# Slab boundary of the two-chain decayed graph kernel: PE issue order reworked, copying of the sums divided between ScalarE and VectorE

A Trainium2 kernel in raw Bass, reviewed for correctness before it was run.

## The reference

~~~python
import numpy as np
import jax
import jax.numpy as jnp
def _softmax(x, axis=-1):
    return jax.nn.softmax(x, axis=axis)
def _gelu(x):
    return jax.nn.gelu(x, approximate=True)
def _silu(x):
    return jax.nn.silu(x)
def _sigmoid(x):
    return jax.nn.sigmoid(x)
def _layernorm(x, axis=-1, eps=1e-5):
    m = jnp.mean(x, axis=axis, keepdims=True)
    v = jnp.var(x, axis=axis, keepdims=True)
    return (x - m) / jnp.sqrt(v + eps)
def _scatter_add(tgt, idx, src, axis=0):
    return tgt.at[idx].add(src)
def _segment_sum(src, seg, n):
    return jax.ops.segment_sum(src, seg, n)
kernel_name = 'mk_adj_resnorm_d1_adj_64_16c427'
def setup_inputs(seed: int = 0):
    np.random.seed(seed)
    _w = jnp.asarray
    def _rec_inputs():
        import jax
        import jax.numpy as jnp
        _gk = jax.random.key(seed)
        x = -9.806e-05 + 1 * jax.random.normal(jax.random.fold_in(_gk, 1), (8192, 64), jnp.float32)
        _a = jax.random.bernoulli(jax.random.fold_in(_gk, 2), 0.00195312, (8192, 8192))
        _a = jnp.logical_or(_a, jnp.swapaxes(_a, -1, -2))
        _a = jnp.logical_or(_a, jnp.eye(8192, dtype=bool))
        _af = _a.astype(jnp.float32)
        adj = _af
        return x, adj
    x, adj = _rec_inputs()
    def _L0_gnn_setup():
        import jax, jax.numpy as jnp
        import numpy as np
        N, D_IN, D_OUT = (8192, 64, 64)
        MAX_NEIGH = 100
        DECAY = 0.5
        key = jax.random.key(seed)
        k1, k2, k3, k4 = jax.random.split(key, 4)
        stdv = 1.0 / np.sqrt(D_OUT)
        inputs = {'input': jax.random.normal(k1, (N, D_IN), dtype=jnp.float32), 'adj': jax.random.randint(k2, (N, N), 0, 2).astype(jnp.float32), 'weight': jax.random.uniform(k3, (D_IN, D_OUT), minval=-stdv, maxval=stdv, dtype=jnp.float32), 'bias': jax.random.uniform(k4, (D_OUT,), minval=-stdv, maxval=stdv, dtype=jnp.float32)}
        return inputs
    _L0_gnn_all = _L0_gnn_setup()
    _L0_gnn_in = {k: v for k, v in _L0_gnn_all.items() if k in ('weight', 'bias', )}
    del _L0_gnn_all
    return {
        "x": x,
        "adj": adj,
        "L0_gnn_weight": _L0_gnn_in["weight"],
        "L0_gnn_bias": _L0_gnn_in["bias"],
    }
def reference(x, adj, L0_gnn_weight, L0_gnn_bias):
    import jax
    import jax.numpy as jnp
    def _L0_gnn_ref(input, adj, weight, bias):
        import jax, jax.numpy as jnp
        import numpy as np
        N, D_IN, D_OUT = (8192, 64, 64)
        MAX_NEIGH = 100
        DECAY = 0.5
        support = input @ weight
        mask = (adj != 0).astype(support.dtype)
        rank = jnp.cumsum(mask, axis=1)
        deg = rank[:, -1:]
        k = jnp.minimum(deg, float(MAX_NEIGH))
        pos = rank - (deg - k)
        w = mask * jnp.where(pos > 0, DECAY ** (k - pos), 0.0)
        out = w @ support + bias
        return out
    x = _layernorm(x + _L0_gnn_ref(x, adj, L0_gnn_weight, L0_gnn_bias), axis=-1)
    return x
_drawn_inputs = setup_inputs
def setup_inputs(seed=0):
    import zlib
    import numpy as np
    out = dict(_drawn_inputs(seed))
    spreads = {}
    factors = {}
    for name, (base, spread) in spreads.items():
        noise = np.random.default_rng([zlib.crc32(name.encode()), seed]).standard_normal(out[name].shape)
        drawn = base * np.exp(spread * noise) if base else spread * noise
        out[name] = jnp.asarray(drawn.astype(out[name].dtype))
    for name, factor in factors.items():
        out[name] = (out[name] * factor).astype(out[name].dtype)
    return out
~~~

## The kernel before

This version passed the check below.

~~~python
def bass_decayed_graph_layernorm(nc, x, x_columns, adj_blocks, weight, bias, out):
    from contextlib import ExitStack
    import concourse.bass as bass
    from concourse import mybir
    fp32, bf16, u16 = mybir.dt.float32, mybir.dt.bfloat16, mybir.dt.uint16
    ALU = mybir.AluOpType
    ACT = mybir.ActivationFunctionType
    AX = mybir.AxisListType
    P = 128
    N, D = x.shape
    BLOCKS = N // P
    SLABS, GROUPS, _, GROUP, ROWS = adj_blocks.shape
    CHAINS = 2
    RUN = ROWS // CHAINS
    TILES = ROWS // P
    RUN_TILES = RUN // P
    RING = 4
    PASS = GROUP * RING
    PASSES = BLOCKS // PASS
    MASKS = 8
    PARTS = 3
    PER_BANK = 2
    BANKS = TILES // PER_BANK
    MAX_NEIGH = 100
    OWN = 128
    SCALE = 2.0 ** (127 - MAX_NEIGH)
    EPS = 1e-5
    PREP = RUN // D
    PREPS = BLOCKS // PREP
    NORM_STEPS = 10
    with ExitStack() as ctx:
        def sb(name, shape, dt):
            return ctx.enter_context(nc.sbuf_tensor(name, shape, dt))
        def pb(name, shape, dt):
            return ctx.enter_context(nc.psum_tensor(name, shape, dt))
        def sem(name):
            return ctx.enter_context(nc.semaphore(name))
        adj_ring = [sb(f"adj_ring{r}", [P, GROUP, ROWS], fp32) for r in range(RING)]
        mask = [sb(f"mask{i}", [P, ROWS], bf16) for i in range(MASKS)]
        wts = [[sb(f"wts{c}_{i}", [P, RUN], bf16) for i in range(2)] for c in range(CHAINS)]
        x_cols = sb("x_cols", [D, N], fp32)
        w_sb = sb("w_sb", [D, D], fp32)
        sup_f = sb("sup_f", [P, 2, PREP * D], fp32)
        left_f = sb("left_f", [P, 2, PREP * D], fp32)
        support = sb("support", [P, BLOCKS, PARTS, D], bf16)
        after = sb("after", [P, P], bf16)
        rest = sb("rest", [P, P], bf16)
        zeros = sb("zeros", [P, RUN], bf16)
        ones = sb("ones", [P, RUN], bf16)
        seed = sb("seed", [P, P], bf16)
        x_bias = sb("x_bias", [P, BLOCKS, D], fp32)
        bias_sb = sb("bias_sb", [P, D], fp32)
        sums = sb("sums", [P, TILES, PARTS, D], fp32)
        y = sb("y", [P, TILES, D], fp32)
        y2 = sb("y2", [P, TILES, D], fp32)
        mean = sb("mean", [P, TILES], fp32)
        var = sb("var", [P, TILES], fp32)
        inv = sb("inv", [P, TILES], fp32)
        minus_half = sb("minus_half", [P, TILES], fp32)
        result = sb("result", [P, TILES, D], fp32)
        count = [pb(f"count{c}", [P, RUN], fp32) for c in range(CHAINS)]
        acc = [pb(f"acc{b}", [P, RUN], fp32) for b in range(BANKS)]
        spare = [pb(f"spare{b}", [P, RUN], fp32) for b in range(2)]
        prep_bank = spare + count + acc
        ones_made = sem("ones_made")
        tri_steps = sem("tri_steps")
        tri_made = sem("tri_made")
        w_loaded = sem("w_loaded")
        cols_loaded = sem("cols_loaded")
        bias_loaded = sem("bias_loaded")
        x_loaded = sem("x_loaded")
        sup_summed = sem("sup_summed")
        sup_copied = sem("sup_copied")
        sup_steps = sem("sup_steps")
        sup_split = sem("sup_split")
        adj_loaded = [sem(f"adj_loaded{r}") for r in range(RING)]
        mask_ready = sem("mask_ready")
        mask_used = sem("mask_used")
        counted = [sem(f"counted{c}") for c in range(CHAINS)]
        wts_ready = [sem(f"wts_ready{c}") for c in range(CHAINS)]
        slab_summed = sem("slab_summed")
        sums_copied = sem("sums_copied")
        norm_steps = sem("norm_steps")
        inverted = sem("inverted")
        stored = sem("stored")
        block = ctx.enter_context(nc.Block())
        @block.sync
        def _(sp):
            sp.dma_start(w_sb[:, :], weight).then_inc(w_loaded, 16)
            sp.dma_start(x_cols[:, :], x_columns).then_inc(cols_loaded, 16)
            def load(r, slab, group):
                return sp.dma_start(adj_ring[r][:, :, :],
                                    adj_blocks[bass.ds(slab, 1), bass.ds(group, 1), :, :, :]
                                    .rearrange("s g p b r -> (s g p) b r")).then_inc(adj_loaded[r], 16)
            def load_pass(slab, q):
                before = sp.snap((slab * PASSES + q) * PASS - PASS)
                for r in range(RING):
                    compared = sp.to_reg(before + (r + 1) * GROUP)
                    load(r, slab, q * RING + r).wait_op(mask_ready, compared, "sem-ge")
            for r in range(RING):
                load(r, 0, r)
            sp.dma_start(bias_sb[:, :], bias.rearrange("(a d) -> a d", a=1).broadcast_to([P, D]))\
              .then_inc(bias_loaded, 16)
            sp.dma_start(x_bias[:, :, :], x.rearrange("(t p) d -> p t d", p=P)).then_inc(x_loaded, 16)
            with sp.Fori(1, PASSES) as q:
                load_pass(0, q)
            with sp.Fori(1, SLABS) as slab:
                with sp.Fori(0, PASSES) as q:
                    load_pass(slab, q)
        @block.gpsimd
        def _(pool):
            pool.memset(zeros[:, :], 0.0).then_inc(ones_made, 1)
            pool.memset(ones[:, :], 1.0).then_inc(ones_made, 1)
            pool.memset(seed[:, :], (MAX_NEIGH - OWN) / P).then_inc(ones_made, 1)
            pool.memset(after[:, :], 0.0).then_inc(tri_steps, 1)
            pool.memset(rest[:, :], -1.0).then_inc(tri_steps, 1)
            pool.wait_ge(tri_steps, 2)
            pool.affine_select(out=after[:, :], in_=after[:, :], compare_op=ALU.is_ge, fill=-1.0,
                               base=0, pattern=[[1, P]], channel_multiplier=-1).then_inc(tri_steps, 1)
            pool.affine_select(out=rest[:, :], in_=rest[:, :], compare_op=ALU.is_ge, fill=0.0,
                               base=0, pattern=[[1, P]], channel_multiplier=-1).then_inc(tri_steps, 1)
            pool.wait_ge(tri_steps, 4)
            pool.affine_select(out=after[:, :], in_=after[:, :], compare_op=ALU.not_equal,
                               fill=float(OWN), base=0, pattern=[[-1, P]], channel_multiplier=1)\
                .then_inc(tri_made, 1)
            pool.affine_select(out=rest[:, :], in_=rest[:, :], compare_op=ALU.not_equal,
                               fill=-1.0 - OWN, base=0, pattern=[[-1, P]], channel_multiplier=1)\
                .then_inc(tri_made, 1)
            pool.memset(minus_half[:, :], -0.5).then_inc(tri_steps, 1)
            pool.wait_ge(tri_steps, 5)
            pool.wait_ge(bias_loaded, 16)
            pool.wait_ge(x_loaded, 16)
            pool.tensor_tensor(x_bias[:, :, :], x_bias[:, :, :],
                               bias_sb[:, :].rearrange("p (a d) -> p a d", a=1).broadcast_to([P, BLOCKS, D]),
                               ALU.add).then_inc(norm_steps, 1)
            out_tiles = out.rearrange("(s t p) d -> s p t d", p=P, t=TILES)
            with pool.Fori(0, SLABS) as slab:
                before = pool.snap(slab * NORM_STEPS + 1)
                pool.wait_ge(norm_steps, before + (NORM_STEPS - 1))
                pool.tensor_tensor(inv[:, :], var[:, :], minus_half[:, :], ALU.pow).then_inc(inverted, 1)
                pool.wait_ge(norm_steps, before + NORM_STEPS)
                pool.dma_start(out_tiles[bass.ds(slab, 1), :, :, :].rearrange("s p t d -> (s p) t d"),
                               result[:, :, :]).then_inc(stored, 16)
            pool.wait_ge(stored, 16 * SLABS)
        @block.scalar
        def _(act):
            for s in range(PREPS):
                act.wait_ge(sup_summed, s + 1)
                if s >= 2:
                    act.wait_ge(sup_split, s - 1)
                act.activation(sup_f[:, s % 2, :], prep_bank[s][:, :], ACT.Copy, scale=SCALE)\
                   .then_inc(sup_copied, 1)
                first = BLOCKS - (s + 1) * PREP
                act.activation(support[:, first:first + PREP, 0, :],
                               prep_bank[s][:, :].rearrange("p (t d) -> p t d", d=D), ACT.Copy, scale=SCALE)\
                   .then_inc(sup_copied, 1)
            with act.Fori(0, SLABS) as slab:
                with act.Fori(0, PASSES) as q:
                    done = act.snap((slab * PASSES + q) * PASS)
                    for k in range(PASS):
                        for c in range(CHAINS):
                            act.wait_ge(counted[c], done + (k + 1))
                            act.activation(wts[c][k % 2][:, :].bitcast(u16), count[c][:, :], ACT.Relu,
                                           scale=128.0).then_inc(wts_ready[c], 1)
                act.wait_ge(slab_summed, slab + 1)
                act.wait_ge(norm_steps, slab * NORM_STEPS + 1)
                for b in range(BANKS):
                    act.activation(sums[:, b * PER_BANK:(b + 1) * PER_BANK, :, :],
                                   acc[b][:, 0:PER_BANK * PARTS * D]
                                   .rearrange("p (t s d) -> p t s d", t=PER_BANK, s=PARTS),
                                   ACT.Copy).then_inc(sums_copied, 1)
        @block.vector
        def _(dve):
            def split(s):
                first = BLOCKS - (s + 1) * PREP
                tiles = support[:, first:first + PREP, :, :]
                f = sup_f[:, s % 2, :].rearrange("p (t d) -> p t d", d=D)
                left = left_f[:, s % 2, :].rearrange("p (t d) -> p t d", d=D)
                dve.wait_ge(sup_copied, 2 * s + 2)
                dve.tensor_tensor(left, f, tiles[:, :, 0, :], ALU.subtract).then_inc(sup_steps, 1)
                dve.wait_ge(sup_steps, 2 * s + 1)
                dve.tensor_copy(tiles[:, :, 1, :], left).then_inc(sup_steps, 1)
                dve.wait_ge(sup_steps, 2 * s + 2)
                dve.tensor_tensor(tiles[:, :, 2, :], left, tiles[:, :, 1, :], ALU.subtract)\
                   .then_inc(sup_split, 1)
            def compare(k):
                dve.tensor_scalar(mask[k % MASKS][:, :], adj_ring[k // GROUP][:, k % GROUP, :], 0.0, None,
                                  ALU.not_equal).then_inc(mask_ready, 1)
            def compare_pass(slab, q):
                n = dve.snap(slab * PASSES + q)
                used_before = dve.snap(n * PASS - MASKS)
                for k in range(PASS):
                    if k % GROUP == 0:
                        dve.wait_ge(adj_loaded[k // GROUP], (n + 1) * 16)
                    dve.wait_ge(mask_used, used_before + (k + 1))
                    compare(k)
            def norm(slab):
                before = dve.snap(slab * NORM_STEPS + 1)
                steps = [0]
                def step(instruction):
                    instruction.then_inc(norm_steps, 1)
                    steps[0] += 1
                    if steps[0] < NORM_STEPS:
                        dve.wait_ge(norm_steps, before + steps[0])
                def spread(a):
                    return a[:, :].rearrange("p (t a) -> p t a", a=1).broadcast_to([P, TILES, D])
                tt = dve.tensor_tensor
                dve.wait_ge(norm_steps, before)
                dve.wait_ge(sums_copied, (slab + 1) * BANKS)
                step(tt(y[:, :, :], sums[:, :, 2, :], sums[:, :, 1, :], ALU.add))
                step(tt(y[:, :, :], y[:, :, :], sums[:, :, 0, :], ALU.add))
                step(tt(y[:, :, :], y[:, :, :], x_bias[:, bass.ds(slab * TILES, TILES), :], ALU.add))
                step(dve.tensor_reduce(mean[:, :], y[:, :, :], AX.X, ALU.add))
                step(dve.tensor_scalar(mean[:, :], mean[:, :], 1.0 / D, None, ALU.mult))
                step(tt(y[:, :, :], y[:, :, :], spread(mean), ALU.subtract))
                step(tt(y2[:, :, :], y[:, :, :], y[:, :, :], ALU.mult))
                step(dve.tensor_reduce(var[:, :], y2[:, :, :], AX.X, ALU.add))
                step(dve.tensor_scalar(var[:, :], var[:, :], 1.0 / D, EPS, ALU.mult, ALU.add))
                dve.wait_ge(inverted, slab + 1)
                if not isinstance(slab, int) or slab > 0:
                    dve.wait_ge(stored, slab * 16)
                step(tt(result[:, :, :], y[:, :, :], spread(inv), ALU.mult))
                assert steps[0] == NORM_STEPS
            for k in range(PASS):
                if k % GROUP == 0:
                    dve.wait_ge(adj_loaded[k // GROUP], 16)
                if k >= MASKS:
                    dve.wait_ge(mask_used, k - MASKS + 1)
                compare(k)
                if k < PREPS:
                    split(k)
            with dve.Fori(1, PASSES) as q:
                compare_pass(0, q)
            compare_pass(1, 0)
            norm(0)
            with dve.Fori(1, PASSES) as q:
                compare_pass(1, q)
            with dve.Fori(2, SLABS) as slab:
                compare_pass(slab, 0)
                norm(slab - 1)
                with dve.Fori(1, PASSES) as q:
                    compare_pass(slab, q)
            norm(SLABS - 1)
        @block.tensor
        def _(pe):
            mm = nc.tensor.matmul
            pe.wait_ge(w_loaded, 16)
            pe.wait_ge(cols_loaded, 16)
            for s in range(PREPS):
                for t in range(PREP):
                    tile = BLOCKS - (s + 1) * PREP + t
                    last = mm(prep_bank[s][:, t * D:(t + 1) * D], x_cols[:, tile * P:(tile + 1) * P],
                              w_sb[:, :], start=True, stop=True)
                last.then_inc(sup_summed, 1)
            pe.wait_ge(ones_made, 3)
            pe.wait_ge(tri_made, 2)
            def start_slab(slab):
                if isinstance(slab, int):
                    pe.wait_ge(sup_copied, 2 * PREPS)
                for c in range(CHAINS):
                    last = mm(count[c][:, :], seed[:, :], ones[:, :], start=True, stop=True,
                              skip_group_check=True)
                if not isinstance(slab, int):
                    last.then_inc(slab_summed, 1)
                    pe.wait_ge(sums_copied, slab * BANKS)
                for b in range(BANKS):
                    mm(acc[b][:, :], zeros[:, 0:P], zeros[:, :], start=True, stop=True, skip_group_check=True)
            def one_pass(slab, q, first=False):
                done = pe.snap((slab * PASSES + q) * PASS)
                first_blk = pe.snap((BLOCKS - 1) - q * PASS)
                def count_after(c, k):
                    if c == 0:
                        pe.wait_ge(mask_ready, done + (k + 1))
                    mm(count[c][:, :], after[:, :], mask[k % MASKS][:, c * RUN:(c + 1) * RUN],
                       start=False, stop=True, skip_group_check=True).then_inc(counted[c], 1)
                def count_rest_and_add_up(c, k, blk):
                    pe.wait_ge(wts_ready[c], done + (k + 1))
                    last = mm(count[c][:, :], rest[:, :], mask[k % MASKS][:, c * RUN:(c + 1) * RUN],
                              start=False, stop=True, skip_group_check=True)
                    if c == CHAINS - 1:
                        last.then_inc(mask_used, 1)
                    if first and c == 0 and k % PREP == 0:
                        pe.wait_ge(sup_split, k // PREP + 1)
                    for t in range(RUN_TILES):
                        tile = c * RUN_TILES + t
                        at = tile % PER_BANK * PARTS * D
                        last = mm(acc[tile // PER_BANK][:, at:at + PARTS * D],
                                  wts[c][k % 2][:, t * P:(t + 1) * P],
                                  support[:, bass.ds(blk, 1), :, :].rearrange("p b s d -> p (b s d)"),
                                  start=False, stop=True, skip_group_check=True)
                    return last
                count_after(0, 0)
                for k in range(PASS):
                    blk = pe.snap(first_blk - k)
                    count_after(1, k)
                    count_rest_and_add_up(0, k, blk)
                    if k + 1 < PASS:
                        count_after(0, k + 1)
                    last = count_rest_and_add_up(1, k, blk)
                return last
            start_slab(0)
            one_pass(0, 0, first=True)
            pe.wait_ge(sup_split, PREPS)
            with pe.Fori(1, PASSES) as q:
                one_pass(0, q)
            with pe.Fori(1, SLABS) as slab:
                start_slab(slab)
                with pe.Fori(0, PASSES) as q:
                    one_pass(slab, q)
            mm(spare[0][:, 0:P], zeros[:, 0:P], zeros[:, 0:P], start=True, stop=True)\
                .then_inc(slab_summed, 1)
def kernel(**inputs):
    import concourse.bacc as bacc
    import numpy as np
    from concourse import mybir
    from concourse.bass_utils import run_bass_kernel_spmd
    P, GROUP, ROWS = 128, 4, 1024
    x, adj = np.asarray(inputs["x"]), np.asarray(inputs["adj"])
    n = x.shape[0]
    adj_blocks = adj.T.reshape(n // (P * GROUP), GROUP, P, n // ROWS, ROWS)[::-1, ::-1].transpose(3, 0, 2, 1, 4)
    laid_out = {
        "x": x,
        "x_columns": x.T,
        "adj_blocks": adj_blocks,
        "weight": np.asarray(inputs["L0_gnn_weight"]),
        "bias": np.asarray(inputs["L0_gnn_bias"]),
    }
    nc = bacc.Bacc("TRN2", target_bir_lowering=False, num_devices=1)
    arrays, args = {}, []
    for name, a in laid_out.items():
        a = np.ascontiguousarray(a)
        arrays[f"in_{name}"] = a
        args.append(nc.dram_tensor(f"in_{name}", a.shape, mybir.dt.from_np(a.dtype), kind="ExternalInput").ap())
    args.append(nc.dram_tensor("out_0", x.shape, mybir.dt.float32, kind="ExternalOutput").ap())
    bass_decayed_graph_layernorm(nc, *args)
    return run_bass_kernel_spmd(nc, [arrays], core_ids=[0]).results[0]["out_0"]
~~~

## The change

The change shortens the gap between row slabs and keeps TensorE busier inside a slab. Each chain's next `count_after` is issued ahead of the current block's adds, so ScalarE can make the next weights while PE adds. The last block of a slab drops its unneeded `count_rest` and signals `summed[c]` per chain. ScalarE then copies chain 0's two banks and VectorE chain 1's, and the next slab's first counts start before the accumulators are cleared.

~~~diff
--- before.py
+++ after.py
@@ -20,8 +20,10 @@
     MASKS = 8
     PARTS = 3
     PER_BANK = 2
     BANKS = TILES // PER_BANK
+    CHAIN_BANKS = BANKS // CHAINS
+    USED = PER_BANK * PARTS * D
     MAX_NEIGH = 100
     OWN = 128
     SCALE = 2.0 ** (127 - MAX_NEIGH)
     EPS = 1e-5
@@ -61,8 +63,11 @@
         count = [pb(f"count{c}", [P, RUN], fp32) for c in range(CHAINS)]
         acc = [pb(f"acc{b}", [P, RUN], fp32) for b in range(BANKS)]
         spare = [pb(f"spare{b}", [P, RUN], fp32) for b in range(2)]
         prep_bank = spare + count + acc
+        def sums_of(b):
+            return (sums[:, b * PER_BANK:(b + 1) * PER_BANK, :, :],
+                    acc[b][:, 0:USED].rearrange("p (t s d) -> p t s d", t=PER_BANK, s=PARTS))
         ones_made = sem("ones_made")
         tri_steps = sem("tri_steps")
         tri_made = sem("tri_made")
         w_loaded = sem("w_loaded")
@@ -77,10 +82,10 @@
         mask_ready = sem("mask_ready")
         mask_used = sem("mask_used")
         counted = [sem(f"counted{c}") for c in range(CHAINS)]
         wts_ready = [sem(f"wts_ready{c}") for c in range(CHAINS)]
-        slab_summed = sem("slab_summed")
-        sums_copied = sem("sums_copied")
+        summed = [sem(f"summed{c}") for c in range(CHAINS)]
+        sums_copied = [sem(f"sums_copied{c}") for c in range(CHAINS)]
         norm_steps = sem("norm_steps")
         inverted = sem("inverted")
         stored = sem("stored")
         block = ctx.enter_context(nc.Block())
@@ -161,15 +166,12 @@
                         for c in range(CHAINS):
                             act.wait_ge(counted[c], done + (k + 1))
                             act.activation(wts[c][k % 2][:, :].bitcast(u16), count[c][:, :], ACT.Relu,
                                            scale=128.0).then_inc(wts_ready[c], 1)
-                act.wait_ge(slab_summed, slab + 1)
+                act.wait_ge(summed[0], slab + 1)
                 act.wait_ge(norm_steps, slab * NORM_STEPS + 1)
-                for b in range(BANKS):
-                    act.activation(sums[:, b * PER_BANK:(b + 1) * PER_BANK, :, :],
-                                   acc[b][:, 0:PER_BANK * PARTS * D]
-                                   .rearrange("p (t s d) -> p t s d", t=PER_BANK, s=PARTS),
-                                   ACT.Copy).then_inc(sums_copied, 1)
+                for b in range(CHAIN_BANKS):
+                    act.activation(*sums_of(b), ACT.Copy).then_inc(sums_copied[0], 1)
         @block.vector
         def _(dve):
             def split(s):
                 first = BLOCKS - (s + 1) * PREP
@@ -185,16 +187,22 @@
                    .then_inc(sup_split, 1)
             def compare(k):
                 dve.tensor_scalar(mask[k % MASKS][:, :], adj_ring[k // GROUP][:, k % GROUP, :], 0.0, None,
                                   ALU.not_equal).then_inc(mask_ready, 1)
-            def compare_pass(slab, q):
+            def copy_sums(slab):
+                dve.wait_ge(summed[1], slab + 1)
+                for b in range(CHAIN_BANKS, BANKS):
+                    dve.tensor_copy(*sums_of(b)).then_inc(sums_copied[1], 1)
+            def compare_pass(slab, q, sums_before=False):
                 n = dve.snap(slab * PASSES + q)
                 used_before = dve.snap(n * PASS - MASKS)
                 for k in range(PASS):
                     if k % GROUP == 0:
                         dve.wait_ge(adj_loaded[k // GROUP], (n + 1) * 16)
                     dve.wait_ge(mask_used, used_before + (k + 1))
                     compare(k)
+                    if sums_before and k == MASKS - 1:
+                        copy_sums(slab - 1)
             def norm(slab):
                 before = dve.snap(slab * NORM_STEPS + 1)
                 steps = [0]
                 def step(instruction):
@@ -205,9 +213,10 @@
                 def spread(a):
                     return a[:, :].rearrange("p (t a) -> p t a", a=1).broadcast_to([P, TILES, D])
                 tt = dve.tensor_tensor
                 dve.wait_ge(norm_steps, before)
-                dve.wait_ge(sums_copied, (slab + 1) * BANKS)
+                for c in range(CHAINS):
+                    dve.wait_ge(sums_copied[c], (slab + 1) * CHAIN_BANKS)
                 step(tt(y[:, :, :], sums[:, :, 2, :], sums[:, :, 1, :], ALU.add))
                 step(tt(y[:, :, :], y[:, :, :], sums[:, :, 0, :], ALU.add))
                 step(tt(y[:, :, :], y[:, :, :], x_bias[:, bass.ds(slab * TILES, TILES), :], ALU.add))
                 step(dve.tensor_reduce(mean[:, :], y[:, :, :], AX.X, ALU.add))
@@ -230,17 +239,18 @@
                 if k < PREPS:
                     split(k)
             with dve.Fori(1, PASSES) as q:
                 compare_pass(0, q)
-            compare_pass(1, 0)
+            compare_pass(1, 0, sums_before=True)
             norm(0)
             with dve.Fori(1, PASSES) as q:
                 compare_pass(1, q)
             with dve.Fori(2, SLABS) as slab:
-                compare_pass(slab, 0)
+                compare_pass(slab, 0, sums_before=True)
                 norm(slab - 1)
                 with dve.Fori(1, PASSES) as q:
                     compare_pass(slab, q)
+            copy_sums(SLABS - 1)
             norm(SLABS - 1)
         @block.tensor
         def _(pe):
             mm = nc.tensor.matmul
@@ -253,63 +263,62 @@
                               w_sb[:, :], start=True, stop=True)
                 last.then_inc(sup_summed, 1)
             pe.wait_ge(ones_made, 3)
             pe.wait_ge(tri_made, 2)
+            def count_after(c, k, ready=None):
+                if ready is not None:
+                    pe.wait_ge(mask_ready, ready)
+                mm(count[c][:, :], after[:, :], mask[k % MASKS][:, c * RUN:(c + 1) * RUN],
+                   start=False, stop=True, skip_group_check=True).then_inc(counted[c], 1)
             def start_slab(slab):
-                if isinstance(slab, int):
-                    pe.wait_ge(sup_copied, 2 * PREPS)
                 for c in range(CHAINS):
-                    last = mm(count[c][:, :], seed[:, :], ones[:, :], start=True, stop=True,
-                              skip_group_check=True)
-                if not isinstance(slab, int):
-                    last.then_inc(slab_summed, 1)
-                    pe.wait_ge(sums_copied, slab * BANKS)
+                    mm(count[c][:, :], seed[:, :], ones[:, :], start=True, stop=True, skip_group_check=True)
+                    count_after(c, 0, slab * BLOCKS + 1 if c == 0 else None)
                 for b in range(BANKS):
-                    mm(acc[b][:, :], zeros[:, 0:P], zeros[:, :], start=True, stop=True, skip_group_check=True)
-            def one_pass(slab, q, first=False):
+                    if not isinstance(slab, int) and b % CHAIN_BANKS == 0:
+                        pe.wait_ge(sums_copied[b // CHAIN_BANKS], slab * CHAIN_BANKS)
+                    mm(acc[b][:, 0:USED], zeros[:, 0:P], zeros[:, 0:USED], start=True, stop=True,
+                       skip_group_check=True)
+            def one_pass(slab, q, first=False, last=False):
                 done = pe.snap((slab * PASSES + q) * PASS)
                 first_blk = pe.snap((BLOCKS - 1) - q * PASS)
-                def count_after(c, k):
-                    if c == 0:
-                        pe.wait_ge(mask_ready, done + (k + 1))
-                    mm(count[c][:, :], after[:, :], mask[k % MASKS][:, c * RUN:(c + 1) * RUN],
-                       start=False, stop=True, skip_group_check=True).then_inc(counted[c], 1)
-                def count_rest_and_add_up(c, k, blk):
-                    pe.wait_ge(wts_ready[c], done + (k + 1))
-                    last = mm(count[c][:, :], rest[:, :], mask[k % MASKS][:, c * RUN:(c + 1) * RUN],
-                              start=False, stop=True, skip_group_check=True)
-                    if c == CHAINS - 1:
-                        last.then_inc(mask_used, 1)
-                    if first and c == 0 and k % PREP == 0:
-                        pe.wait_ge(sup_split, k // PREP + 1)
-                    for t in range(RUN_TILES):
-                        tile = c * RUN_TILES + t
-                        at = tile % PER_BANK * PARTS * D
-                        last = mm(acc[tile // PER_BANK][:, at:at + PARTS * D],
-                                  wts[c][k % 2][:, t * P:(t + 1) * P],
-                                  support[:, bass.ds(blk, 1), :, :].rearrange("p b s d -> p (b s d)"),
-                                  start=False, stop=True, skip_group_check=True)
-                    return last
-                count_after(0, 0)
                 for k in range(PASS):
                     blk = pe.snap(first_blk - k)
-                    count_after(1, k)
-                    count_rest_and_add_up(0, k, blk)
-                    if k + 1 < PASS:
-                        count_after(0, k + 1)
-                    last = count_rest_and_add_up(1, k, blk)
-                return last
+                    for c in range(CHAINS):
+                        pe.wait_ge(wts_ready[c], done + (k + 1))
+                        ends = last and k == PASS - 1
+                        if not ends:
+                            rows = slice(c * RUN, (c + 1) * RUN)
+                            count_rest = mm(count[c][:, :], rest[:, :], mask[k % MASKS][:, rows],
+                                            start=False, stop=True, skip_group_check=True)
+                            if c == CHAINS - 1:
+                                count_rest.then_inc(mask_used, 1)
+                            count_after(c, (k + 1) % PASS, done + (k + 2) if c == 0 else None)
+                        if first and c == 0 and k % PREP == 0:
+                            pe.wait_ge(sup_split, k // PREP + 1)
+                        for t in range(RUN_TILES):
+                            tile = c * RUN_TILES + t
+                            at = tile % PER_BANK * PARTS * D
+                            add = mm(acc[tile // PER_BANK][:, at:at + PARTS * D],
+                                     wts[c][k % 2][:, t * P:(t + 1) * P],
+                                     support[:, bass.ds(blk, 1), :, :].rearrange("p b s d -> p (b s d)"),
+                                     start=False, stop=True, skip_group_check=True)
+                            if ends and c == CHAINS - 1 and t == 0:
+                                add.then_inc(mask_used, 1)
+                        if ends:
+                            add.then_inc(summed[c], 1)
+            pe.wait_ge(sup_copied, 2 * PREPS)
             start_slab(0)
             one_pass(0, 0, first=True)
             pe.wait_ge(sup_split, PREPS)
-            with pe.Fori(1, PASSES) as q:
+            with pe.Fori(1, PASSES - 1) as q:
                 one_pass(0, q)
+            one_pass(0, PASSES - 1, last=True)
             with pe.Fori(1, SLABS) as slab:
                 start_slab(slab)
-                with pe.Fori(0, PASSES) as q:
+                with pe.Fori(0, PASSES - 1) as q:
                     one_pass(slab, q)
-            mm(spare[0][:, 0:P], zeros[:, 0:P], zeros[:, 0:P], start=True, stop=True)\
-                .then_inc(slab_summed, 1)
+                one_pass(slab, PASSES - 1, last=True)
 def kernel(**inputs):
     import concourse.bacc as bacc
     import numpy as np
     from concourse import mybir
~~~

## The check

The check is the build for the chip, then a run in the instruction-level simulator with its race detector on. The run must end, and the outputs must be finite and agree with the reference within bounds. The ways it can end:

A. it passes
B. a data race: two accesses to the same memory (SBUF, PSUM or DRAM) that nothing orders, a PSUM bank conflict among them
C. a semaphore race: a wait that different increments can meet, or an increment or clear that is not ordered with a wait and can change what the wait sees
D. deadlock or hang: instructions wait on each other for ever, whether the build finds the cycle, the simulator stops, or the run times out
E. NaN or inf turns up in an output or on the way
F. wrong values: finite, but they differ from the reference by more than the check allows
G. a read of memory that was never written or still holds another tile's data, or an access out of bounds
H. the build refuses the kernel: no space, an operand or instruction that the hardware rules do not allow, or a check of the builder such as low-precision accumulation
I. the chip stops the program with an error

## The review, before the run

Sizes: BLOCKS=64, SLABS=8, PASS=16, PASSES=4, MASKS=8, BANKS=4, CHAIN_BANKS=2, USED=384. PSUM holds 2 spare, 2 count and 4 acc banks, all eight, as before.

**`counted` and `wts_ready`.** `start_slab` gives one `counted[c]`. Each of the 63 blocks that do not end the slab gives one more, so 64 per slab. ScalarE waits for `done + (k + 1)`, and `wts_ready[c]` also rises 64 per slab.

**count banks.** `count_rest` follows `pe.wait_ge(wts_ready[c], done + (k + 1))`, so ScalarE has finished reading. The ending block keeps that wait for both chains, so the next slab's seed matmul is ordered after ScalarE's last read. The dropped `count_rest` loses nothing, because the seed uses `start=True`.

**wts reuse.** ScalarE rewrites `wts[c][k % 2]` after `count_after(c, k)`. That matmul is issued in trip k-1, behind the adds of trip k-2, the last readers of that buffer. At a slab boundary it comes behind every add of the old slab.

**Masks.** `mask_used` rises once per block. In the ending block it sits on chain 1's first add, later in PE order than both `count_after` reads of that mask. The earlier version already relied on a later matmul's completion covering earlier matmuls. The index `(k + 1) % PASS` wraps to mask 0, which is right since 16 is a multiple of 8. The wait `done + (k + 2)` names exactly that block.

**acc banks.** Chain 0 uses banks 0 and 1, chain 1 uses 2 and 3 (`tile // PER_BANK`). `summed[c]` sits on the chain's fourth add. The clears wait for `sums_copied[0]`, then `sums_copied[1]`, at `slab * 2`, and each copier adds 2 per slab. ScalarE may read banks 0 and 1 while PE writes 2 and 3 or VectorE reads them. These are different banks, so there is no collision.

**Written bits.** The clear covers columns 0:384 with `start=True`, which resets the bank's bits and sets those columns. The adds touch 0:192 and 192:384, and the copies read only 0:USED. The stale prep data in 384:512 is never read. The Trainium skill's "PSUM — Partial Sum Buffer" page supports this reading of the bits.

**sums.** ScalarE writes tiles 0–3 after `norm_steps >= slab * 10 + 1`, so the previous norm is done. VectorE writes tiles 4–7 after the previous norm's first two steps, the only readers, which it waited for. `norm` waits for both semaphores at `(slab + 1) * 2`, so its own copies are fenced too.

**Least trusted place: VectorE's copy in the middle of `compare_pass`.** Take slab 1.
- Compares 0–7 need `mask_used` from 57 to 64. PE reaches 64 in the last block of slab 0 without any new mask.
- `copy_sums(0)` then waits for `summed[1] >= 1`, raised three adds later.
- PE's new `count_after(0, 0)` needs `mask_ready >= 65`, met by compare 0.
- Clearing banks 2 and 3 needs `sums_copied[1] >= 2`, given before compare 8.
- Compare 8 needs `mask_used >= 65`, possible only after those clears. VectorE has already copied, so no cycle closes. A copy placed one compare later would hang.
- ScalarE's copy for slab 1 needs norm(0), which VectorE runs after pass 0 of slab 1.

The tail closes: `copy_sums(7)` waits for 8, and ScalarE's last copy needs `norm_steps >= 71`, which norm(6) gives.

**Startup.** `sup_copied >= 16` still precedes any write to prep banks. The `sup_split` waits still cover blocks 63–56 and 55–48, then all 8. PE runs 1 + 2 + 1 passes in slab 0 and 3 + 1 after it.

**Build.** `snap` on plain integers and register expressions in waits were already used. The copy has matching [128, 2, 3, 64] fp32 operands. No matmul receives two increments, since t=0 and t=3 differ. Numerics are unchanged.

Chances: A 92%, B 2%, C 1%, D 2%, E 0.5%, F 1%, G 0.5%, H 1%, I 0%.

Forecast: A.

## The result

The version passed the check.

## Why

The run ended with no race reported and with outputs within bounds. The code shows why at each risky place. The slips named below were not run.

**VectorE's copy inside `compare_pass`.** In code order VectorE runs compares 0–7 of the new slab, then `copy_sums`, then compare 8. PE runs the old slab's adds, then the new slab's first counts, then the clears, then the first block.
- For slab 1, `used_before` is 56, so compares 0–7 need `mask_used` 57 to 64. The last block of slab 0 supplies 64 without a new mask.
- `copy_sums(0)` waits for `summed[1] >= 1`, which chain 1's fourth add of that block raises.
- Compare 8 needs 65. That comes from the first block of slab 1, behind the clears, which wait for `sums_copied[1]` to reach 2.
- The line `if sums_before and k == MASKS - 1:` therefore sits at the latest place that works. With the copy after compare 8, VectorE would wait for PE and PE for VectorE.

**`mask_used` in the ending block.** The dropped `count_rest` used to carry this increment. The line `if ends and c == CHAINS - 1 and t == 0:` puts it on an add behind both `count_after` reads of that mask. Without it, slab 0 would reach only 63, and compare 7 of slab 1, which needs 64, would hang.

**`counted` totals.** `start_slab` gives one increment per chain and the 63 blocks that do not end the slab give one each. The total of 64 per slab agrees with ScalarE's wait for `done + (k + 1)`. A `count_after` left in the ending block would give 65, and ScalarE could read the next slab's counts before their matmul.

**The count banks and `wts`.** `pe.wait_ge(wts_ready[c], done + (k + 1))` stands before every `count_rest` and in the ending block too. It holds PE's next write, or the next slab's seed, behind ScalarE's read. `count_after(c, k + 1)` now comes before block k's adds, but ScalarE then fills the other of two `wts` buffers. That buffer's last readers, the adds of block k-1, are earlier in PE order. With one buffer ScalarE could overwrite weights still being read.

**The accumulators.** Chain 0 adds into banks 0 and 1, chain 1 into 2 and 3. Each `summed[c]` rises on the chain's fourth add, and the Trainium skill's "TensorE: Matmul & The Clock Gate" page says matmuls complete in program order. From slab 1 on, each pair of banks is cleared only after its own copier has finished, by `pe.wait_ge(sums_copied[b // CHAIN_BANKS], slab * CHAIN_BANKS)`. Waiting for one copier only would let PE clear banks that the other still reads.

**The narrower clear.** The clear, both adds (0:192 and 192:384) and the copy all stay within `USED`, 384 columns. Old prep data in the rest of the bank is not read again after ScalarE's copies of it at startup.

**Reads of `sums`.** `norm` waits for both `sums_copied` semaphores, the one VectorE itself raises included. The skill's "VectorE: DVE Perf Modes" page says that its DRAIN does not make a same-engine read-after-write safe.

The evidence does not settle whether the change saves time; no timing is shown.

## On a chip

The code's semaphores, together with PE completing its matmuls in program order, order each pair of conflicting accesses traced above, but the pass does not show timing or the chip's own behaviour when different engines work on different banks at once. The Trainium skill's "PSUM — Partial Sum Buffer" page measured such pairs on different banks as clean and overlapping access within one bank and quadrant as an error. No chip run is shown.

## The review in hindsight

The forecast was right. The deciding step was the count at the slab boundary: compares 0–7 need `mask_used` 57 to 64, all of which the old slab supplies, while compare 8 needs 65, which PE can give only after the clears. That showed both that no cycle closes at this copy and that the copy has no room to move later.

The review also recounted `counted` and `mask_used` for the ending block, where a matmul that carried an increment had been removed. It checked the widths of the clear, the adds and the copy against one another instead of trusting the name `USED`. Reading these lines again shows no real flaw in its argument. Its statement that a copy one compare later would hang follows from the counts but was not run.

## What to carry to other kernels

When work moves from one engine to another, place it in the new engine's instruction order and compute the first wait after it: here the copy had to come before the first compare that needs progress PE makes only after the copy. When an instruction that carries an increment is dropped on the last trip, recount that semaphore per outer trip and check that its new carrier completes after every read it releases. When a producer is issued one block earlier, find the last reader of the buffer that its consumer will fill.
